# Graph attention, layer norm, expert routing, graph convolution and batch norm

A Trainium2 kernel in raw Bass, and a series of changes to it. Each change is traced through the code, then its result is given.

The kernel handles 16 graphs of 512 nodes. In every engine `graphs` walks 16 slots of four steps per graph, then a tail pass with b = 16. While graph b runs its attention, tasks ending in "-" finish graph b - 1 (projection, layer norm, routing, expert, adjacency) and tasks ending in "+" prepare graph b + 1. Matmul operands are split into a high part, written mainly by the scalar engine, and a low remainder, written mainly by the vector engine, and are multiplied in three passes; the sync queue loads weights and restacks queries and keys, and Pool folds the attention rows. Order between engines comes only from counting semaphores: `wait(eng, s, b, per, more)` waits for `per * b + more`, so every semaphore awaited through it must rise by a fixed amount per graph. After the graphs, batch norm, a residual and a last normalisation run over `OUT_ORDER`.

## The inputs

The reference program's inputs, by name, type and shape:

~~~text
x: float32 [16, 512, 512]
adj: float32 [16, 512, 512]
L0_gnn_Wq: float32 [512, 512]
L0_gnn_Wk: float32 [512, 512]
L0_gnn_Wv: float32 [512, 512]
L0_gnn_Wo: float32 [512, 512]
L1_gnn_router_w: float32 [512, 4]
L1_gnn_router_b: float32 [4]
L1_gnn_expert_w: float32 [4, 512, 512]
L1_gnn_bn_gamma: float32 [4, 512]
L1_gnn_bn_beta: float32 [4, 512]
~~~

## The kernel

This version passes the check below. Parts that the changes do not touch are left out, as marked.

~~~python
from contextlib import ExitStack
import concourse.bass as bass
from concourse import mybir
P = 128
F32 = mybir.dt.float32
F32R = mybir.dt.float32r
I32 = mybir.dt.int32
ALU = mybir.AluOpType
ACT = mybir.ActivationFunctionType
AX = mybir.AxisListType
EPS = 1e-5
HEADS = 16
HG = 4
LEAD = 12
ACT_ROOT = (6, 2)
DVE_ROOT = (6, 3)
EXP_LEAD = 10
TOTAL_UNITS = 2
DVE_TURNED = 3
TASKS = [
    ("V", 0), ("V", 1), ("V", 2), ("V", 3),
    ("K", 2), ("O-", 0), ("O-", 1), ("Q", 3), ("O-", 2), ("K", 3),
    ("O-", 3),
    ("Q+", 0), ("K+", 0), ("sum-", 0), ("S-", 0), ("route-", 0), ("S-", 1),
    ("Q+", 1), ("S-", 2), ("K+", 1), ("S-", 3),
    ("M-", 0), ("M-", 1), ("M-", 2), ("M-", 3), ("Q+", 2),
]
COST = {"sum-": 0.7, "route-": 0.1}
HALF_SLOTS = [4, 4] * 2 + [3, 3] * 4 + [4, 0] + [3, 3] + [2, 1.5] + [3.3, 3.3] * 7
AHEAD = [("Q+", 0), ("K+", 0), ("Q+", 1), ("K+", 1), ("Q+", 2)]
SPLIT_SLOTS = {1: 0, 3: 1, 5: 2, 7: 3, 9: 4}
def build_gnn_layers(nc, x, xT, adj, adjT, wqT, wkT, wvT, woT, router_w, router_b, experts, gammaT, betaT, out):
    B, N, D = x.shape
    NT = N // P
    DT = D // P
    E = experts.shape[0]
    HD = D // HEADS
    GROUPS = HEADS // HG
    UNITS = GROUPS * NT
    STEPS = UNITS * HG
    PAIRS = UNITS // 2
    BN_OPS = 2 * DT
    HALF_SCALE = 0.5 * float(D) ** -0.5
    assert (N, D, E, HD, HG * HD) == (512, 512, 4, 32, P)
    def by_tile(w):
        return w.rearrange("(t p) n -> p t n", p=P)
    ctx = ExitStack()
    with ctx:
        def sb(name, shape, dt=F32):
            return ctx.enter_context(nc.sbuf_tensor(name, shape, dt))
        def pb(name):
            return ctx.enter_context(nc.psum_tensor(name, [P, 512], F32))
        def sem(name):
            return ctx.enter_context(nc.semaphore(name))
        qk_dram = nc.dram_tensor("qk_split", (2, GROUPS, P, 2, DT, P), F32, kind="Internal").ap()
        vo_dram = nc.dram_tensor("vo_split", (2, P, 2, DT, D), F32, kind="Internal").ap()
        ex_dram = nc.dram_tensor("expert_split", (E, P, 2, DT, D), F32, kind="Internal").ap()
        x1_dram = nc.dram_tensor("x1_kept", (B, NT, P, D), F32, kind="Internal").ap()
        mixed_dram = nc.dram_tensor("mixed_kept", (B, DT, P, N), F32, kind="Internal").ap()
        def overlaid(views, name, shape, dt=F32R):
            with ExitStack() as over:
                plain = [over.enter_context(nc.sbuf_tensor(f"{name}_{n}", [P, 4, 512], F32)) for n in range(views)]
            return [w[:, :, :] for w in plain], sb(name, shape, dt)
# ... lines 64 to 135 left out
        def wait(eng, s, b, per, more):
            if isinstance(b, int):
                if per * b + more > 0:
                    eng.wait_ge(s, per * b + more)
            else:
                assert per * 2 + more > 0
                eng.wait_ge(s, b * per + more)
                if eng.engine == mybir.EngineType.SP:
                    settle(eng)
        def settle(eng):
            eng.sem_inc(passed_sp if eng.engine == mybir.EngineType.SP else passed_dve, 1)
        def dram(ap, b, off):
            if isinstance(b, int):
                return ap[b + off]
            rest = " ".join(f"d{i}" for i in range(2, len(ap.shape)))
            return ap[bass.ds(b + off, 1)].rearrange(f"a d1 {rest} -> (a d1) {rest}")
        def present(name, has_prev, has_next, attends):
            if name.endswith("-"):
                return has_prev
            if name.endswith("+"):
                return has_next
            return attends
        EMPTIED = {0: -1, 5: 0, 7: 1, 8: 2, 9: 3, 11: 4, 13: 5, 15: 6}
# ... lines 159 to 186 left out
        def bank_at(b, task):
            if b == B and task[0] in ("O-", "S-"):
                return (s_bank + t_bank)[task[1]]
            return p_bank[bank_of[task]]
        def wo_home(b):
            return slot_a if b < B else q_stack
        def adj_home(b):
            return slot_b if b < B else xt
        def x1_home(b):
            return x1 if b < B else adj_t
        def x1_lo_home(b):
            return x1_lo if b < B else v_lo
        def wait_bank(eng, b, task, kind, kind_before):
            t, back = bank_user_before(task, kind, kind_before)
            s, per, more = done_by(b, t)
            wait(eng, s, b, per, more - per * back)
# ... lines 203 to 210 left out
        def plan(u, kind):
            return [[c for c in step_chunks[HG * u + j] if present(c[0][0], *kind)] for j in range(HG)]
        def three_pass(eng, bank, lhs, rhs, kt, last):
            eng.matmul(bank, lhs(0), rhs(0), start=(kt == 0), stop=False)
            eng.matmul(bank, lhs(0), rhs(1), start=False, stop=False)
            return eng.matmul(bank, lhs(1), rhs(0), start=False, stop=last)
# ... lines 217 to 277 left out
        def wait_stacked(eng, which, b, g):
            wait(eng, (q_stacked, k_stacked)[which][g % 2], b, GROUPS // 2 * 256, (g // 2 + 1) * 256)
# ... lines 280 to 288 left out
        def wait_turned(eng, b, r):
            u, j = divmod(r, HG)
            if j == DVE_TURNED:
                wait(eng, dve_pt, b, UNITS, u + 1)
            else:
                wait(eng, act_pt, b, (HG - 1) * UNITS, (HG - 1) * u + j + 1 - (j > DVE_TURNED))
        def pe_turn(eng, b, r):
            u, j = divmod(r, HG)
            wait(eng, act_exp, b, STEPS, r + 1)
            wait_turned(eng, b, r - 2)
            for m in range(NT):
                mm = eng.transpose(t_bank[r % 2][:, m * P:(m + 1) * P],
                                   att[:, u % 4, j, m * P:(m + 1) * P], ident[:, :])
            mm.then_inc(pe["turn"], 1)
# ... lines 303 to 335 left out
        def act_task(eng, b, task, kind):
            name, i = task
            bank = bank_at(b, task)
            if name[0] in "QK":
                which = "QK".index(name[0])
                g = i if not name.endswith("+") else GROUPS + i
                wait(eng, pe[name[0]], b, GROUPS, g + 1)
                wait_stacked(eng, which, b, g - 1)
                eng.activation(qk_t[:, which, 0, :], bank[:, :], ACT.Copy,
                               scale=HALF_SCALE if which == 0 else 1.0).then_inc(act_hi[name[0]], 1)
            elif name == "V":
                wait(eng, pe["V"], b, NT, i + 1)
                if i == 0:
                    wait(eng, pe["pv"], b, PAIRS, 0)
                eng.activation(v[:, i, :], bank[:, :], ACT.Copy).then_inc(act_v, 1)
            elif name == "S-":
                wait(eng, pe["S"], b, NT, i + 1 - NT)
                if i == 0:
                    wait(eng, pe["M"], b, DT, -DT)
                    if isinstance(b, int) and b == 1:
                        eng.wait_ge(st_split, 16 * SPLIT_STORES)
                eng.activation(sup[:, 0, i, :], bank[:, :], ACT.Copy).then_inc(act_hi["S"], 1)
            elif name == "M-":
                wait(eng, pe["M"], b, DT, i + 1 - DT)
                if i == 0 and b == B:
                    wait(eng, st_mixed, b, 16 * DT, -16 * DT)
                    wait(eng, dve_bn, b, BN_OPS, -BN_OPS)
                eng.activation(x1[:, i, :], bank[:, :], ACT.Copy).then_inc(act_mixed, 1)
        def act_exp_step(eng, b, r):
            u, j = divmod(r, HG)
            wait(eng, dve_logit, b, STEPS, r + 1)
            wait(eng, pool_fold1, b, STEPS, r + 1)
            eng.activation(att[:, u % 4, j, :], att[:, u % 4, j, :], ACT.Exp, bias=nmax[:, u % 4, j:j + 1],
                           scale=-1.0, accum_out=rsum[:, u % 4, j:j + 1]).then_inc(act_exp, 1)
        def act_spread_out(eng, b, pair):
            wait(eng, pe["pv"], b, PAIRS, pair + 1)
            wait(eng, dve_ot, b, PAIRS, pair)
            eng.activation(spread[:, :], o_bank[pair % 2][:, 2 * P:4 * P], ACT.Copy).then_inc(act_spread, 1)
        def act_ot_hi(eng, b, pair):
            g, half = divmod(pair % PAIRS, 2)
            wait(eng, dve_scaled, b, PAIRS, pair + 1)
            if pair == 0:
                wait(eng, pe["O"], b, NT, 2 - NT)
            elif pair == 1:
                wait(eng, pe["O"], b, NT, 0)
            eng.activation(ot[:, 0, g, half * 256:half * 256 + 256], spread[:, :], ACT.Copy).then_inc(act_ot, 1)
        def act_root(eng, b):
            wait(eng, dve_ln, b, 8, 0)
            wait(eng, dve_newton, b, 3, -3)
            eng.activation(ln_var, ln_mv[:, :, 1], ACT.Ln, bias=eps_c[:, :]).then_inc(act_std, 1)
            wait(eng, act_std, b, 2, -1)
            eng.activation(ln_std, ln_var, ACT.Exp, scale=-0.5).then_inc(act_std, 1)
        def act_slot(eng, b, u, kind, kind_before):
            has_prev, has_next, attends = kind
            work = plan(u, kind) if u >= 0 else [[]] * HG
            for j in range(HG):
                if u == 7 and j >= 2 and has_prev:
                    for t in (2 * j - 4, 2 * j - 3):
                        wait(eng, dve_x1, b, NT, t + 1 - NT)
                        wait(eng, pe["S"], b, DT, -DT)
                        eng.activation(x1t[:, t, :], x1_home(b)[:, t, :], ACT.Copy).then_inc(act_hi["X"], 1)
                if u == 2 and has_prev and attends:
                    if j == 0:
                        wait(eng, pe["V"], b, NT, NT)
                        wait(eng, ld_at, b, 16, 0)
                    eng.activation(slot_b[:, 0, j, :], stage[:, j, :], ACT.Copy).then_inc(act_at, 1)
                if u == 13 and attends and not has_next:
                    if j == 0:
                        wait(eng, pe["V"], b, NT, NT)
                        wait(eng, pe["Q"], b, GROUPS, GROUPS)
                        wait(eng, pe["K"], b, GROUPS, GROUPS)
                        wait(eng, ld_at, b, 16, 16)
                    eng.activation(xt[:, 0, j, :], stage[:, j, :], ACT.Copy).then_inc(act_at, 1)
                if u == 6 and has_next:
                    if j == 0:
                        wait(eng, pe["K"], b, GROUPS, GROUPS)
                        wait(eng, pe["Q"], b, GROUPS, GROUPS)
                        wait(eng, ld_xt, b, 16, 32)
                    eng.activation(xt[:, 0, j, :], stage[:, j, :], ACT.Copy).then_inc(act_xt, 1)
                r = HG * u + j
                e = r + EXP_LEAD
                exps = e >= 0 and ((attends and e < STEPS) or (has_next and e >= STEPS))
                behind_pv = u % 2 == 0 and j == 0
                if exps and behind_pv:
                    act_exp_step(eng, b, e)
                if attends and r >= 0 and j != DVE_TURNED:
                    wait(eng, pe["turn"], b, STEPS, r + 1)
                    if behind_pv:
                        wait(eng, pe["pv"], b, PAIRS, u // 2)
                    eng.activation(pt[:, j, :, (u % 2) * P:(u % 2 + 1) * P],
                                   t_bank[r % 2][:, :].rearrange("p (m n) -> p m n", m=NT),
                                   ACT.Copy).then_inc(act_pt, 1)
                if exps and not behind_pv:
                    act_exp_step(eng, b, e)
                for task, c in work[j]:
                    if c == 3:
                        act_task(eng, b, task, kind)
                if (u, j) == ACT_ROOT and has_prev:
                    act_root(eng, b)
                if u in EMPTIED and (attends if u else has_prev):
                    if j == 0:
                        act_spread_out(eng, b, EMPTIED[u])
                    if j == 2:
                        act_ot_hi(eng, b, EMPTIED[u])
        def dve_logits(eng, b, r):
            u, j = divmod(r, HG)
            t = u % NT
            wait(eng, pe["score"], b, STEPS, r + 1)
# ... lines 444 to 452 left out
        def dve_turned(eng, b, r):
            u, j = divmod(r, HG)
            wait(eng, pe["turn"], b, STEPS, r + 1)
            wait(eng, pe["pv"], b, PAIRS, u // 2)
            eng.tensor_copy(pt[:, j, :, (u % 2) * P:(u % 2 + 1) * P],
                            t_bank[r % 2][:, :].rearrange("p (m n) -> p m n", m=NT)).then_inc(dve_pt, 1)
        def dve_total(eng, b, u):
            wait(eng, pool_fold2, b, STEPS, HG * (u + 1))
            eng.tensor_reduce(total[:, u % 4, :], fold2[:, u % 2, :, :], AX.X, ALU.add).then_inc(dve_total_done, 1)
        def dve_weights(eng, b, pair):
            at = slice(2 * pair % 4, 2 * pair % 4 + 2)
# ... lines 464 to 466 left out
            eng.scalar_tensor_tensor(out=live[:, :, :], in0=total[:, at, :], scalar=0.0, in1=nmax[:, at, :],
                                     op0=ALU.not_equal, op1=ALU.logical_or).then_inc(dve_stat, 1)
            eng.reciprocal(rsum[:, at, :], rsum[:, at, :]).then_inc(dve_stat, 1)
            wait(eng, dve_stat, b, 2 * PAIRS, 2 * (pair + 1))
            wait(eng, pe["pv"], b, PAIRS, pair)
            eng.tensor_tensor(weight[:, :, :, :],
                              rsum[:, at, :].rearrange("p a (j o) -> p a j o", o=1).to_broadcast([P, 2, HG, HD]),
                              live[:, :, :].rearrange("p a (j o) -> p a j o", o=1).to_broadcast([P, 2, HG, HD]),
                              ALU.mult).then_inc(dve_weight, 1)
        def dve_scale(eng, b, pair):
            wait(eng, act_spread, b, PAIRS, pair + 1)
            eng.tensor_tensor(spread[:, :], o_bank[pair % 2][:, 0:256], spread[:, :], ALU.mult).then_inc(dve_scaled, 1)
        def dve_rstd(eng, b):
            wait(eng, act_std, b, 2, 0)
            eng.scalar_tensor_tensor(out=ln_half, in0=ln_mv[:, :, 1], scalar=EPS, in1=ln_std, op0=ALU.add,
                                     op1=ALU.mult).then_inc(dve_newton, 1)
            wait(eng, dve_newton, b, 3, -2)
            eng.scalar_tensor_tensor(out=ln_half, in0=ln_half, scalar=-0.5, in1=ln_std, op0=ALU.mult,
                                     op1=ALU.mult).then_inc(dve_newton, 1)
            wait(eng, dve_newton, b, 3, -1)
            eng.scalar_tensor_tensor(out=ln_rstd, in0=ln_half, scalar=1.5, in1=ln_std, op0=ALU.add,
                                     op1=ALU.mult).then_inc(dve_newton, 1)
            wait(eng, dve_newton, b, 3, 0)
        def dve_low(eng, dst, src, hi, scale=1.0):
            if scale == 1.0:
                return eng.tensor_tensor(dst, src, hi.bitcast(F32), ALU.subtract)
            return eng.scalar_tensor_tensor(out=dst, in0=src, scalar=scale, in1=hi.bitcast(F32), op0=ALU.mult,
                                            op1=ALU.subtract)
        def dve_task(eng, b, task, kind):
            name, i = task
            bank = bank_at(b, task)
            if name[0] in "QK":
                which = "QK".index(name[0])
                g = i if not name.endswith("+") else GROUPS + i
                wait(eng, act_hi[name[0]], b, GROUPS, g + 1)
                dve_low(eng, qk_t[:, which, 1, :], bank[:, :], qk_t[:, which, 0, :],
                        HALF_SCALE if which == 0 else 1.0).then_inc(dve_lo[name[0]], 1)
            elif name == "O-":
                wait(eng, pe["O"], b, NT, i + 1 - NT)
                wait(eng, ld_x, b, 16, 0)
                eng.tensor_tensor(x1_home(b)[:, i, :], bank[:, :], x1_home(b)[:, i, :], ALU.add).then_inc(dve_y, 1)
                wait(eng, dve_y, b, NT, i + 1 - NT)
                eng.bn_stats(ln_raw[:, i, :], x1_home(b)[:, i, :]).then_inc(dve_ln, 1)
                wait(eng, dve_ln, b, 8, 2 * i + 1 - 8)
                settle(eng)
                eng.bn_aggr(ln_mv[:, i, :], ln_raw[:, i, :]).then_inc(dve_ln, 1)
            elif name == "sum-":
                wait(eng, pe["sum"], b, 1, 0)
                wait(eng, ld_rw, b, 16, 0)
                eng.tensor_tensor_reduce(out=bank[0:E, :], in0=bank[0:E, :], in1=stage[0:E, 0, :], scale=1.0 / N, scalar=0.0,
                                         op0=ALU.mult, op1=ALU.add, accum_out=score).then_inc(dve_mean, 1)
            elif name == "route-":
                wait(eng, pe["route"], b, 1, 0)
                eng.tensor_tensor(rt[:, 0, :], bank[:, 0:E], rb[:, :], ALU.add).then_inc(dve_route, 1)
                wait(eng, dve_route, b, 4, -3)
                eng.tensor_reduce(rt[:, 1, 0:1], rt[:, 0, :], AX.X, ALU.max).then_inc(dve_route, 1)
                wait(eng, dve_route, b, 4, -2)
                eng.tensor_scalar(rt[:, 2, :], rt[:, 0, :], rt[:, 1, 0:1], -float(E), ALU.is_ge,
                                  ALU.mult).then_inc(dve_route, 1)
                wait(eng, dve_route, b, 4, -1)
                eng.tensor_tensor(rt[:, 3, :], rt[:, 2, :], iota4[:, :], ALU.add).then_inc(dve_route, 1)
            elif name == "S-":
                wait(eng, act_hi["S"], b, DT, i + 1 - DT)
                dve_low(eng, sup[:, 1, i, :], bank[:, :], sup[:, 0, i, :]).then_inc(dve_lo["S"], 1)
            elif name == "M-":
                wait(eng, act_mixed, b, DT, i + 1 - DT)
                eng.bn_stats(ln_raw[:, i, :], x1[:, i, :]).then_inc(dve_bn, 1)
                wait(eng, dve_bn, b, BN_OPS, 2 * i + 1 - BN_OPS)
                eng.bn_aggr(bn_mv[:, b - 1, i, :], ln_raw[:, i, :]).then_inc(dve_bn, 1)
        def dve_choose(eng, b):
# ... lines 537 to 539 left out
            eng.tensor_scalar(pick[:, :], rt[:, 1, 1:2], float(E), float(E - 1), ALU.add,
                              ALU.min).then_inc(dve_pick, 1)
            eng.tensor_scalar(rt[:, 2, :], iota4[:, :], float(E), None, ALU.subtract).then_inc(dve_pick, 1)
            wait(eng, dve_pick, b, 3, 0)
            row = slice(b - 1, b) if isinstance(b, int) else bass.ds(b - 1, 1)
            eng.tensor_scalar(chosen[:, row, :], rt[:, 2:3, :], rt[:, 1, 1:2], None,
                              ALU.is_equal).then_inc(dve_choice, 1)
        def dve_counts(eng):
            eng.wait_ge(dve_choice, B)
            eng.wait_ge(pool_fold2, B * STEPS)
            eng.tensor_reduce(bn_share, chosen.rearrange("p b e -> p e b"), AX.X, ALU.add).then_inc(dve_count, 1)
            eng.wait_ge(dve_count, 1)
            eng.tensor_scalar(bn_share, bn_share, float(N), 1.0, ALU.mult, ALU.max).then_inc(dve_count, 1)
            eng.wait_ge(dve_count, 2)
            eng.reciprocal(bn_share, bn_share).then_inc(dve_count, 1)
            eng.wait_ge(dve_count, 3)
            eng.tensor_scalar(bn_share, bn_share, float(N), None, ALU.mult).then_inc(dve_count, 1)
        def dve_slot(eng, b, u, kind, kind_before):
            has_prev, has_next, attends = kind
            work = plan(u, kind) if u >= 0 else [[]] * HG
            for j in range(HG):
                if u == 6 and has_next:
                    wait(eng, act_xt, b, DT, DT + j + 1)
                    dve_low(eng, xt[:, 1, j, :], stage[:, j, :], xt[:, 0, j, :]).then_inc(dve_xt, 1)
                r = HG * u + j
                ahead = u + TOTAL_UNITS
                if (attends and r + LEAD < STEPS) or (has_next and r + LEAD >= STEPS):
                    dve_logits(eng, b, r + LEAD)
                if attends and r >= 0 and j == DVE_TURNED:
                    dve_turned(eng, b, r)
                if j == 1 and ahead >= 0 and (attends if ahead < UNITS else has_next):
                    dve_total(eng, b, ahead)
                if j == 3 and u >= 0 and u % 2 == 0 and attends:
                    dve_weights(eng, b, u // 2)
                if u in EMPTIED and (attends if u else has_prev):
                    pair = EMPTIED[u]
                    if j == 1:
                        dve_scale(eng, b, pair)
                    if j == 3:
                        g, half = divmod(pair % PAIRS, 2)
                        wait(eng, act_ot, b, PAIRS, pair + 1)
                        dve_low(eng, ot[:, 1, g, half * 256:half * 256 + 256], spread[:, :],
                                ot[:, 0, g, half * 256:half * 256 + 256]).then_inc(dve_ot, 1)
                if (u, j) == DVE_ROOT and has_prev:
                    dve_rstd(eng, b)
                if (u, j) in ((6, 3), (7, 0)) and has_prev:
                    for t in (0, 1) if j == 3 else (2, 3):
                        eng.tensor_scalar(x1_home(b)[:, t, :], x1_home(b)[:, t, :], ln_mv[:, t, 0:1], ln_rstd[:, t:t + 1],
                                          ALU.subtract, ALU.mult).then_inc(dve_x1, 1)
                if u == 8 and j in (1, 2) and has_prev:
                    if j == 1:
                        wait(eng, act_hi["X"], b, NT, 0)
                        if b < B:
                            wait(eng, st_x1, b, 16, 0)
                        else:
                            wait(eng, pe["pv"], b, PAIRS, 0)
                    for t in (2 * j - 2, 2 * j - 1):
                        dve_low(eng, x1_lo_home(b)[:, t, :], x1_home(b)[:, t, :], x1t[:, t, :]).then_inc(dve_lo["X"], 1)
                for task, c in work[j]:
                    if c == 3:
                        dve_task(eng, b, task, kind)
                        if task[0] == "route-":
                            dve_choose(eng, b)
                            if b == B:
                                dve_counts(eng)
        def pool_slot(eng, b, u, kind, kind_before):
            has_prev, has_next, attends = kind
            for j in range(HG):
                r = HG * u + j + LEAD
                if (attends and r < STEPS) or (has_next and r >= STEPS):
# ... lines 610 to 612 left out
                    a = att[:, uu % 4, jj, :]
                    eng.tensor_tensor(fold1[:, :], a[:, 0:256], a[:, 256:512], ALU.add).then_inc(pool_fold1, 1)
                    wait(eng, pool_fold1, b, STEPS, r + 1)
                    eng.tensor_tensor(fold1[:, 0:P], fold1[:, 0:P], fold1[:, P:2 * P],
                                      ALU.add).then_inc(pool_halved, 1)
                    wait(eng, pool_halved, b, STEPS, r + 1)
                    if jj == 0:
                        wait(eng, dve_total_done, b, UNITS, uu - 1)
                    eng.tensor_tensor(fold2[:, uu % 2, jj, :], fold1[:, 0:P // 2], fold1[:, P // 2:P],
                                      ALU.add).then_inc(pool_fold2, 1)
                if u == 14 and attends and not has_next:
                    wait(eng, act_at, b, NT, j + 1)
                    eng.tensor_tensor(xt[:, 1, j, :], stage[:, j, :], xt[:, 0, j, :].bitcast(F32),
                                      ALU.subtract).then_inc(pool_at, 1)
                if u in (2, 3) and j % 2 == 1 and has_prev and attends:
                    t = 2 * (u - 2) + j // 2
                    wait(eng, act_at, b, NT, t + 1 - NT)
                    eng.tensor_tensor(slot_b[:, 1, t, :], stage[:, t, :], slot_b[:, 0, t, :].bitcast(F32),
                                      ALU.subtract).then_inc(pool_at, 1)
        def stack(eng, b, which, g):
            src_sem_hi, src_sem_lo = act_hi["QK"[which]], dve_lo["QK"[which]]
            wait(eng, src_sem_hi, b, GROUPS, g + 1)
            wait(eng, src_sem_lo, b, GROUPS, g + 1)
            wait(eng, pe["score"], b, STEPS, NT * HG * (g - 1))
            dst = (q_stack, k_stack)[which][:, g % 2]
            done = (q_stacked, k_stacked)[which][g % 2]
            for block in range(4):
                part = block // 2 if which == 0 else block % 2
                for j in range(HG):
                    eng.dma_start(dst[block * HD:(block + 1) * HD, j, :].bitcast(F32),
                                  qk_t[j * HD:(j + 1) * HD, which, part, :].bitcast(F32)).then_inc(done, 16)
        def load_qk_w(eng, b, which, g):
            wait(eng, pe["QK"[which]], b, GROUPS, g)
            eng.dma_start(qk_w[:, which].bitcast(F32), qk_dram[which, g % GROUPS]).then_inc((ld_qw, ld_kw)[which], 16)
        def sp_slot(eng, b, u, kind, kind_before):
            has_prev, has_next, attends = kind
            if u == 0 and has_prev and attends:
                wait(eng, pe["M"], b, DT, -DT)
                if isinstance(b, int) and b == 1:
                    eng.wait_ge(st_split, 16 * SPLIT_STORES)
                eng.dma_start(slot_a[:].bitcast(F32), vo_dram[1]).then_inc(ld_wo, 16)
                wait(eng, act_xt, b, DT, DT)
# ... lines 655 to 659 left out
                wait(eng, dve_bn, b, BN_OPS, -BN_OPS)
                eng.dma_start(x1[:, :, :], dram(x, b, -1).rearrange("(t p) n -> p t n", p=P)).then_inc(ld_x, 16)
            if u == 4 and has_next:
                wait(eng, pool_at, b, NT, 0)
# ... lines 664 to 734 left out
        def fetch_mixed(eng, i):
            eng.dma_start(y_home[i], mixed_dram[i].rearrange("t p n -> p t n")).then_inc(f_load[i], 16)
        def fetch_x1(eng, i):
            eng.dma_start(z_home[i], x1_dram[i].rearrange("t p n -> p t n")).then_inc(f_load[i], 16)
        def fetch(eng, i):
            fetch_mixed(eng, i)
            fetch_x1(eng, i)
# ... lines 742 to 791 left out
        SPLIT_STORES = 4 + 4 + 1 + 1 + E
        def dve_split_weights(eng, raw, hilo, n):
            eng.tensor_copy(hilo[:, 0].bitcast(F32R), raw).then_inc(dve_split, 1)
            eng.wait_ge(dve_split, 2 * n + 1)
            eng.tensor_tensor(hilo[:, 1].bitcast(F32R), raw, hilo[:, 0], ALU.subtract).then_inc(dve_split, 1)
        FIRST, MID, LAST, TAIL = (False, True, True), (True, True, True), (True, False, True), (True, False, False)
        def graphs(eng, slot, ahead=None, in_first=None):
            for u in range(-(LEAD // HG), 0):
                slot(eng, 0, u, FIRST, None)
            for u in range(UNITS):
                slot(eng, 0, u, FIRST, None)
                if in_first:
                    in_first(u)
            for u in range(UNITS):
                slot(eng, 1, u, MID, FIRST)
            for b in range(2, B - 1):
                for u in range(UNITS):
                    slot(eng, b, u, MID, MID)
            for u in range(UNITS):
                slot(eng, B - 1, u, LAST, MID)
            for u in range(UNITS):
                slot(eng, B, u, TAIL, LAST)
# ... lines 814 to 816 left out
        bn_moment = fold1[:, 48:48 + 2 * DT * E].rearrange("p (t s e) -> p t s e", t=DT, s=2)
        bn_affine = fold1[:, 80:80 + 2 * DT * E].rearrange("p (t s e) -> p t s e", t=DT, s=2)
        bn_tmp = fold1[:, 112:112 + B * DT].rearrange("p (b t) -> p b t", b=B)
        bn_shift = fold1[:, 176:176 + DT * E].rearrange("p (t e) -> p t e", t=DT)
        g_affine = spread[:, 0:2 * B * DT].rearrange("p (b t s) -> p b t s", b=B, t=DT)
        f_stat = weight.rearrange("p a j d -> p (a j d)")
        f_sum, f_mean, f_var, f_std, f_rstd = [
            f_stat[:, 2 * NT * n:2 * NT * (n + 1)].rearrange("p (a t) -> p a t", a=2) for n in range(5)]
        OUT_ORDER = [B - 1] + list(range(B - 1))
        POOL_CHANNELS = (2, 3)
        POOL_ROWS = (3,)
        block = ctx.enter_context(nc.Block())
        @block.sync
        def _(sp):
            sp.dma_start(raw_buf[0], early[0]).then_inc(ld_raw, 16)
            sp.dma_start(stage[:, :, :], xT[0].rearrange("(t p) n -> p t n", p=P)).then_inc(ld_xt, 16)
            sp.wait_ge(ld_raw, 16)
            sp.dma_start(raw_buf[1], early[1]).then_inc(ld_raw, 16)
            sp.dma_start(rb[:, :], router_b[0:1, :].to_broadcast([P, E])).then_inc(ld_const, 16)
            sp.wait_ge(ld_raw, 32)
            sp.dma_start(x1[:, :, :], by_tile(wvT)).then_inc(ld_raw, 16)
            for t in range(NT):
                sp.dma_start(adj_t[:, t, :], adj[0, t * P:(t + 1) * P, :]).then_inc(ld_adj[t], 16)
            stack(sp, 0, 0, 0)
            stack(sp, 0, 1, 0)
            for which in range(2):
                sp.wait_ge(dve_split, 2 * (which + 1))
                for g in range(GROUPS):
                    sp.dma_start(qk_dram[which, g],
                                 hilo_buf[which][:, :, :, g * P:(g + 1) * P].bitcast(F32)).then_inc(st_split, 16)
            sp.wait_ge(dve_split, 6)
            sp.dma_start(vo_dram[0], slot_b[:].bitcast(F32)).then_inc(st_split, 16)
            stack(sp, 0, 0, 1)
            stack(sp, 0, 1, 1)
            sp.wait_ge(st_split, 16 * 9)
            load_qk_w(sp, 0, 1, 2)
            load_qk_w(sp, 0, 0, 3)
            def late_weights(u):
                if u in SPLIT_SLOTS:
                    n = SPLIT_SLOTS[u]
                    if n == 0:
                        sp.dma_start(x1[:, :, :], late[0]).then_inc(ld_raw, 16)
                    sp.wait_ge(dve_split, 6 + 2 * (n + 1))
                    sp.dma_start(vo_dram[1] if n == 0 else ex_dram[n - 1], sup_w).then_inc(st_split, 16)
                    if n + 1 < len(late):
                        sp.dma_start(x1[:, :, :], late[n + 1]).then_inc(ld_raw, 16)
            graphs(sp, sp_slot, in_first=late_weights)
            sp.wait_ge(st_x1, 16 * (B - 1))
            sp.wait_ge(st_mixed, 16 * DT * (B - 1))
            for n, i in enumerate(OUT_ORDER):
                sp.wait_ge(dve_out, (NT - len(POOL_ROWS)) * (n + 1))
                sp.wait_ge(pool_out, len(POOL_ROWS) * (n + 1))
                sp.dma_start(out[i].rearrange("(t p) n -> p t n", p=P), z_home[i]).then_inc(f_store, 16)
                if n == 1:
                    fetch_mixed(sp, 12)
                if n == 3:
                    fetch(sp, 13)
                if n == 5:
                    fetch(sp, 14)
            sp.wait_ge(f_store, 16 * B)
        @block.gpsimd
        def _(pool):
            pool.memset(ident[:, :], 0.0).then_inc(pool_const, 1)
            pool.memset(ones_r[:, :].bitcast(F32), 1.0).then_inc(pool_const, 1)
            pool.memset(eps_c[:, :], EPS).then_inc(pool_const, 1)
            for e in range(E):
                pool.memset(iota4[:, e:e + 1], float(e)).then_inc(pool_const, 1)
            pool.wait_ge(pool_const, 3 + E)
            pool.affine_select(out=ident[:, :], in_=ident[:, :], compare_op=ALU.not_equal, fill=1.0, base=0,
                               pattern=[[-1, P]], channel_multiplier=1).then_inc(pool_const, 1)
            graphs(pool, pool_slot)
            def affine(n):
                i = OUT_ORDER[n]
                if i < B - 1:
                    pool.wait_ge(f_load[i], 32)
                for t in POOL_CHANNELS:
                    pool.tensor_scalar(y_home[i][:, t, :], y_home[i][:, t, :], g_affine[:, i, t, 0:1],
                                       g_affine[:, i, t, 1:2], ALU.mult, ALU.add).then_inc(pool_affine, 1)
            def normed(n):
                z = z_home[OUT_ORDER[n]]
                pool.wait_ge(dve_frstd, n + 1)
                for t in POOL_ROWS:
                    pool.tensor_scalar(z[:, t, :], z[:, t, :], f_mean[:, n % 2, t:t + 1], f_rstd[:, n % 2, t:t + 1],
                                       ALU.add, ALU.mult).then_inc(pool_out, 1)
            pool.wait_ge(dve_bnorm, 2)
            affine(0)
            affine(1)
            for n in range(B):
                if n + 2 < B:
                    affine(n + 2)
                normed(n)
        @block.scalar
        def _(act):
            act.preload_act_table_set("natural_log_exp_and_others")
            act.wait_ge(pool_const, 4 + E)
            act.wait_ge(ld_xt, 16)
            act.activation(xt[:, 0, :, :], stage[:, :, :], ACT.Copy).then_inc(act_xt, DT)
            for task in AHEAD:
                act_task(act, -1, task, FIRST)
            act.wait_ge(st_split, 16 * 9)
            graphs(act, act_slot)
            act.wait_ge(dve_bnorm, 1)
            act.activation(bn_moment[:, :, 1, :], bn_moment[:, :, 1, :], ACT.Sqrt, bias=eps_c[:, :]).then_inc(act_bnorm, 1)
            def relu(n):
                i = OUT_ORDER[n]
                if i < B - 1:
                    act.wait_ge(f_load[i], 32)
                for t in range(DT):
                    if t not in POOL_CHANNELS:
                        act.activation(y_home[i][:, t, :], y_home[i][:, t, :], ACT.Relu, bias=g_affine[:, i, t, 1:2],
                                       scale=g_affine[:, i, t, 0:1]).then_inc(act_relu, 1)
            def deviation(n):
                i = OUT_ORDER[n]
                act.wait_ge(dve_fmean, n + 1)
                for t in range(NT):
                    act.activation(y_home[i][:, t, :], z_home[i][:, t, :], ACT.Square, bias=f_mean[:, n % 2, t:t + 1],
                                   accum_out=f_var[:, n % 2, t:t + 1]).then_inc(act_square, 1)
                act.wait_ge(act_square, NT * (n + 1))
                act.activation(f_std[:, n % 2, :], f_var[:, n % 2, :], ACT.Sqrt, bias=eps_c[:, :],
                               scale=1.0 / D).then_inc(act_fstd, 1)
            act.wait_ge(dve_bnorm, 2)
            relu(0)
            relu(1)
            for n in range(B):
                if n + 2 < B:
                    relu(n + 2)
                deviation(n)
        @block.vector
        def _(dve):
            dve.wait_ge(ld_raw, 16)
            dve_split_weights(dve, raw_buf[0], sup_w, 0)
            dve.wait_ge(act_xt, DT)
            dve_low(dve, xt[:, 1, :, :], stage[:, :, :], xt[:, 0, :, :]).then_inc(dve_xt, DT)
            dve.wait_ge(ld_raw, 32)
            dve_split_weights(dve, raw_buf[1], ot[:].bitcast(F32), 1)
            for task in AHEAD[:2]:
                dve_task(dve, -1, task, FIRST)
            dve.wait_ge(ld_raw, 48)
            dve_split_weights(dve, x1[:, :, :], slot_b[:].bitcast(F32), 2)
            for task in AHEAD[2:]:
                dve_task(dve, -1, task, FIRST)
            dve.wait_ge(st_split, 16 * 9)
            dve.wait_ge(pool_const, 4 + E)
            dve.wait_ge(ld_const, 16)
            def late_weights(u):
                if u in SPLIT_SLOTS:
                    n = SPLIT_SLOTS[u]
                    dve.wait_ge(ld_raw, 16 * (3 + n + 1))
                    dve.wait_ge(st_split, 16 * (9 + n))
                    dve_split_weights(dve, x1[:, :, :], sup_w, 3 + n)
            graphs(dve, dve_slot, in_first=late_weights)
            chain = [0]
            def link(ins):
                chain[0] += 1
                ins.then_inc(dve_chain, 1)
                dve.wait_ge(dve_chain, chain[0])
            dve.wait_ge(ld_const, 48)
            dve.wait_ge(dve_bn, BN_OPS * B)
            dve.wait_ge(dve_count, 4)
            dve.wait_ge(pe["pv"], PAIRS * B)
# ... lines 977 to 998 left out
            link(dve.tensor_tensor(by_graph,
# ... lines 1000 to 1002 left out
                                   ALU.mult))
            dve.tensor_reduce(g_affine.rearrange("p b t s -> p b (t s)"), by_graph, AX.X, ALU.add).then_inc(dve_bnorm, 1)
            def residual(n):
                i = OUT_ORDER[n]
# ... lines 1007 to 1017 left out
                if n > 1:
                    dve.wait_ge(pool_out, len(POOL_ROWS) * (n - 1))
                    dve.wait_ge(dve_out, (NT - len(POOL_ROWS)) * (n - 1))
                dve.tensor_scalar(f_mean[:, n % 2, :], f_sum[:, n % 2, :], -1.0 / D, None, ALU.mult).then_inc(dve_fmean, 1)
            def normed(n):
                z = z_home[OUT_ORDER[n]]
                dve.wait_ge(act_fstd, n + 1)
                dve.reciprocal(f_rstd[:, n % 2, :], f_std[:, n % 2, :]).then_inc(dve_frstd, 1)
                dve.wait_ge(dve_frstd, n + 1)
                for t in range(NT):
                    if t not in POOL_ROWS:
                        dve.tensor_scalar(z[:, t, :], z[:, t, :], f_mean[:, n % 2, t:t + 1],
                                          f_rstd[:, n % 2, t:t + 1], ALU.add, ALU.mult).then_inc(dve_out, 1)
# ... lines 1031 to 1036 left out
        def _(eng):
            eng.wait_ge(pool_const, 4 + E)
            eng.wait_ge(ld_const, 16)
            for n, task in enumerate(AHEAD):
                earlier = [t for t in AHEAD[:n] if bank_of[t] == bank_of[task]]
                if earlier:
                    s, per, more = done_by(-1, earlier[-1])
                    wait(eng, s, -1, per, more)
                which = "QK".index(task[0][0])
                eng.wait_ge(dve_split, 2 * (which + 1))
                eng.wait_ge(act_xt, DT)
                eng.wait_ge(dve_xt, DT)
                for c in range(DT):
                    mm = three_pass(eng, p_bank[bank_of[task]][:, :],
                                    lambda h: hilo_buf[which][:, h, c, task[1] * P:(task[1] + 1) * P],
                                    lambda h: xt[:, h, c, :], c, c == DT - 1)
                mm.then_inc(pe[task[0][0]], 1)
            graphs(eng, pe_slot)
            for n, i in enumerate(OUT_ORDER):
                eng.wait_ge(act_relu, (DT - len(POOL_CHANNELS)) * (n + 1))
                eng.wait_ge(pool_affine, len(POOL_CHANNELS) * (n + 1))
                for t in range(NT):
                    if NT * n + t >= 8:
                        eng.wait_ge(dve_res, NT * n + t - 7)
                    for c in range(DT):
                        mm = eng.transpose(back_bank[(NT * n + t) % 8][:, c * P:(c + 1) * P],
                                           y_home[i][:, c, t * P:(t + 1) * P], ident[:, :])
                    mm.then_inc(pe_back, 1)
_OUT = (16, 512, 512)
def kernel(**inputs):
# ... lines 1067 to 1069 left out
    def flip(a):
        return np.ascontiguousarray(np.swapaxes(np.asarray(a), -1, -2))
# ... lines 1072 to 1083 left out
    for name, a in laid:
        arrays[f"in_{name}"] = a
        args.append(nc.dram_tensor(f"in_{name}", a.shape, mybir.dt.from_np(a.dtype), kind="ExternalInput").ap())
    args.append(nc.dram_tensor("out_0", _OUT, F32, kind="ExternalOutput").ap())
# ... lines 1088 to 1091 left out
~~~

## The check

Each version is built for the chip and then run in the instruction-level simulator with its race detector on. The run must end, and the outputs must be finite and agree with the reference within bounds. A version can fail by a data race (a PSUM bank conflict among them), a semaphore race, a deadlock, NaN or inf, wrong values, a read of memory that it has not written, or a refusal by the build. The simulator fills memory that was never written with NaN and refuses most reads of bytes that still belong to an earlier tile.

## Change 1, to the kernel above

~~~diff
--- before.py
+++ after.py
@@ -12,8 +12,6 @@
 HEADS = 16
 HG = 4
 LEAD = 12
-ACT_ROOT = (6, 2)
-DVE_ROOT = (6, 3)
 EXP_LEAD = 10
 TOTAL_UNITS = 2
 DVE_TURNED = 3
@@ -379,21 +377,20 @@
             elif pair == 1:
                 wait(eng, pe["O"], b, NT, 0)
             eng.activation(ot[:, 0, g, half * 256:half * 256 + 256], spread[:, :], ACT.Copy).then_inc(act_ot, 1)
-        def act_root(eng, b):
-            wait(eng, dve_ln, b, 8, 0)
-            wait(eng, dve_newton, b, 3, -3)
-            eng.activation(ln_var, ln_mv[:, :, 1], ACT.Ln, bias=eps_c[:, :]).then_inc(act_std, 1)
-            wait(eng, act_std, b, 2, -1)
-            eng.activation(ln_std, ln_var, ACT.Exp, scale=-0.5).then_inc(act_std, 1)
         def act_slot(eng, b, u, kind, kind_before):
             has_prev, has_next, attends = kind
             work = plan(u, kind) if u >= 0 else [[]] * HG
             for j in range(HG):
-                if u == 7 and j >= 2 and has_prev:
-                    for t in (2 * j - 4, 2 * j - 3):
-                        wait(eng, dve_x1, b, NT, t + 1 - NT)
-                        wait(eng, pe["S"], b, DT, -DT)
-                        eng.activation(x1t[:, t, :], x1_home(b)[:, t, :], ACT.Copy).then_inc(act_hi["X"], 1)
+                if (u, j) == (2, 0) and not attends:
+                    wait(eng, dve_newton, b, 13, -13)
+                    eng.activation(ln_std, ln_mv[:, :, 1], ACT.Sqrt, bias=eps_c[:, :]).then_inc(act_std, 1)
+                if (u, j) == (6, 2) and not attends:
+                    wait(eng, dve_ln, b, 8, 0)
+                    eng.activation(ln_std, ln_mv[:, :, 1], ACT.Sqrt, bias=eps_c[:, :]).then_inc(act_std, 1)
+                if u == 7 and has_prev:
+                    wait(eng, dve_x1, b, NT, j + 1 - NT)
+                    wait(eng, pe["S"], b, DT, -DT)
+                    eng.activation(x1t[:, j, :], x1_home(b)[:, j, :], ACT.Copy).then_inc(act_hi["X"], 1)
                 if u == 2 and has_prev and attends:
                     if j == 0:
                         wait(eng, pe["V"], b, NT, NT)
@@ -430,8 +427,6 @@
                 for task, c in work[j]:
                     if c == 3:
                         act_task(eng, b, task, kind)
-                if (u, j) == ACT_ROOT and has_prev:
-                    act_root(eng, b)
                 if u in EMPTIED and (attends if u else has_prev):
                     if j == 0:
                         act_spread_out(eng, b, EMPTIED[u])
@@ -477,16 +472,29 @@
             wait(eng, act_spread, b, PAIRS, pair + 1)
             eng.tensor_tensor(spread[:, :], o_bank[pair % 2][:, 0:256], spread[:, :], ALU.mult).then_inc(dve_scaled, 1)
         def dve_rstd(eng, b):
-            wait(eng, act_std, b, 2, 0)
-            eng.scalar_tensor_tensor(out=ln_half, in0=ln_mv[:, :, 1], scalar=EPS, in1=ln_std, op0=ALU.add,
-                                     op1=ALU.mult).then_inc(dve_newton, 1)
-            wait(eng, dve_newton, b, 3, -2)
-            eng.scalar_tensor_tensor(out=ln_half, in0=ln_half, scalar=-0.5, in1=ln_std, op0=ALU.mult,
-                                     op1=ALU.mult).then_inc(dve_newton, 1)
-            wait(eng, dve_newton, b, 3, -1)
-            eng.scalar_tensor_tensor(out=ln_rstd, in0=ln_half, scalar=1.5, in1=ln_std, op0=ALU.add,
-                                     op1=ALU.mult).then_inc(dve_newton, 1)
-            wait(eng, dve_newton, b, 3, 0)
+            if b == B:
+                eng.wait_ge(act_std, 2)
+                eng.reciprocal(ln_rstd, ln_std).then_inc(dve_newton, 1)
+                eng.wait_ge(dve_newton, 13 * (B - 1) + 1)
+                return
+            n = 13
+            count = [0]
+            def link(ins):
+                count[0] += 1
+                ins.then_inc(dve_newton, 1)
+                wait(eng, dve_newton, b, n, count[0] - n)
+            wait(eng, dve_ln, b, 8, 0)
+            link(eng.tensor_scalar(ln_var, ln_mv[:, :, 1], EPS, None, ALU.add))
+            link(eng.tensor_scalar(ln_half.bitcast(I32), ln_var.bitcast(I32), 1, None, ALU.logical_shift_right))
+            link(eng.tensor_copy(ln_std, ln_half.bitcast(I32)))
+            link(eng.tensor_scalar(ln_rstd.bitcast(I32), ln_std, -1.0, float(0x5f3759df), ALU.mult, ALU.add))
+            for _ in range(3):
+                link(eng.scalar_tensor_tensor(out=ln_half, in0=ln_var, scalar=-0.5, in1=ln_rstd, op0=ALU.mult,
+                                              op1=ALU.mult))
+                link(eng.tensor_tensor(ln_half, ln_half, ln_rstd, ALU.mult))
+                link(eng.scalar_tensor_tensor(out=ln_rstd, in0=ln_half, scalar=1.5, in1=ln_rstd, op0=ALU.add,
+                                              op1=ALU.mult))
+            assert count[0] == n
         def dve_low(eng, dst, src, hi, scale=1.0):
             if scale == 1.0:
                 return eng.tensor_tensor(dst, src, hi.bitcast(F32), ALU.subtract)
@@ -580,7 +588,7 @@
                         wait(eng, act_ot, b, PAIRS, pair + 1)
                         dve_low(eng, ot[:, 1, g, half * 256:half * 256 + 256], spread[:, :],
                                 ot[:, 0, g, half * 256:half * 256 + 256]).then_inc(dve_ot, 1)
-                if (u, j) == DVE_ROOT and has_prev:
+                if (u, j) == (6, 2) and has_prev:
                     dve_rstd(eng, b)
                 if (u, j) in ((6, 3), (7, 0)) and has_prev:
                     for t in (0, 1) if j == 3 else (2, 3):
@@ -823,7 +831,7 @@
         f_sum, f_mean, f_var, f_std, f_rstd = [
             f_stat[:, 2 * NT * n:2 * NT * (n + 1)].rearrange("p (a t) -> p a t", a=2) for n in range(5)]
         OUT_ORDER = [B - 1] + list(range(B - 1))
-        POOL_CHANNELS = (2, 3)
+        POOL_CHANNELS = (3,)
         POOL_ROWS = (3,)
         block = ctx.enter_context(nc.Block())
         @block.sync
@@ -907,7 +915,6 @@
                 normed(n)
         @block.scalar
         def _(act):
-            act.preload_act_table_set("natural_log_exp_and_others")
             act.wait_ge(pool_const, 4 + E)
             act.wait_ge(ld_xt, 16)
             act.activation(xt[:, 0, :, :], stage[:, :, :], ACT.Copy).then_inc(act_xt, DT)
~~~

The layer-norm inverse root moves to a shift estimate and three Newton rounds on the vector engine, the tail using Sqrt and reciprocal; copies into `x1t` are spread out and `POOL_CHANNELS` shrinks. Two things are to be checked: whether the Sqrt at slot (2, 0) is ordered against the tail's other accesses of `ln_mv` and `ln_std`, and whether every `dve_newton` wait matches 13 increments a graph.

`_OUT` gives B = 16, so `not attends` selects the tail, b = 16. At (2, 0) the scalar engine waits for `dve_newton` at 13 * 16 - 13 = 195, fifteen graphs of 13 links, so older vector-engine writes of `ln_mv` and uses of `ln_std` are over. It then reads all of `ln_mv[:, :, 1]`. The tail's `O-` tasks write `ln_mv[:, i, :]` with `bn_aggr`. They wait on `pe["O"]`, `ld_x`, `dve_y` and `dve_ln`; the scalar engine's part in `ot` ends in slot 0, ahead of the Sqrt. The vector engine awaits `act_std` only in `dve_rstd`. So that read and the first `bn_aggr` are unordered.

The Sqrt at (6, 2) also rewrites `ln_std` without waiting for the first one, but it waits for `dve_ln` at 128, so the `bn_aggr` writes come earlier.

Each link of graph b waits for 13(b - 1) + count, and the tail's reciprocal makes 196, the number awaited. These counts match. `dve_rstd` uses the second Sqrt's result, so nothing uses the first one's values; the detector finds a race on `ln_mv`.

Verdict: it fails with a data race.

Result: the version failed with a data race.

~~~text
RaceCondition: Single-core race (core 0)
WRITE(small) without proper synchronization with prior op READ(small) which is Activation instruction #2546, but this WRITE is only synchronized with Activation instructions through #2545.
Prior Instruction I-17874 : ACT Activation wait:S[dve_newton]>=195 out=[dt.float32@small_set+24:[[64, 128], [1, 4]]] in=[dt.float32@small_set+57:[[64, 128], [2, 4]], dt.float32@small_set+1:[[64, 128], [1, 1]], 1, 0] func=ActivationFunctionType.Sqrt  update:S[act_std]++1
Current Instruction I-25355 : DVE BNStatsAggregate out=[dt.float32@small_set+56:[[64, 128], [1, 2]]] in=[dt.float32@ln_raw_set:[[24, 128], [1, 6]]]  update:S[dve_ln]++1
~~~

## Change 2, to the kernel above

~~~diff
--- before.py
+++ after.py
@@ -389,11 +389,17 @@
             has_prev, has_next, attends = kind
             work = plan(u, kind) if u >= 0 else [[]] * HG
             for j in range(HG):
-                if u == 7 and j >= 2 and has_prev:
-                    for t in (2 * j - 4, 2 * j - 3):
-                        wait(eng, dve_x1, b, NT, t + 1 - NT)
-                        wait(eng, pe["S"], b, DT, -DT)
-                        eng.activation(x1t[:, t, :], x1_home(b)[:, t, :], ACT.Copy).then_inc(act_hi["X"], 1)
+                if (u, j) == (2, 0) and not attends:
+                    wait(eng, dve_newton, b, 1, -1)
+                    eng.activation(ln_std[:, 0:1], eps_c[:, :], ACT.Sqrt, bias=eps_c[:, :]).then_inc(act_std, 1)
+                if (u, j) == (6, 2) and not attends:
+                    eng.wait_ge(act_std, 1)
+                    wait(eng, dve_ln, b, 8, 0)
+                    eng.activation(ln_std, ln_mv[:, :, 1], ACT.Sqrt, bias=eps_c[:, :]).then_inc(act_std, 1)
+                if u == 7 and has_prev:
+                    wait(eng, dve_x1, b, NT, j + 1 - NT)
+                    wait(eng, pe["S"], b, DT, -DT)
+                    eng.activation(x1t[:, j, :], x1_home(b)[:, j, :], ACT.Copy).then_inc(act_hi["X"], 1)
                 if u == 2 and has_prev and attends:
                     if j == 0:
                         wait(eng, pe["V"], b, NT, NT)
~~~

For the tail, `act_slot` gains two Sqrt activations into `ln_std`, each incrementing `act_std`, and the copies into `x1t` are spread one per step over slot 7. Two things are to be checked: whether the `act_std` waits in `act_root` and `dve_rstd` still stand for the Ln and Exp results, and whether the first Sqrt's `dve_newton` wait covers `dve_rstd`'s last read of `ln_std`.

`act_root` adds two to `act_std` in each of graphs 1 to 15, so it stands at 30 when the tail, b = 16, begins. The Sqrts make 31 and 32, then Ln and Exp 33 and 34. `wait(eng, act_std, b, 2, -1)` asks for 31 and `wait(eng, act_std, b, 2, 0)` for 32. Neither stands for Ln or Exp any more, and `dve_rstd` can be let through with a square root in `ln_std`.

`wait(eng, dve_newton, b, 1, -1)` asks for 15 of the 45 increments already due. Another line covers it: the scalar engine's last `x1t` copy of graph 15 waited for `dve_x1` at 60, raised after `wait(eng, dve_newton, b, 3, 0)`.

The Sqrt at (6, 2) writes `ln_std`, whose first column the Sqrt at (2, 0) wrote. Between them stand `eng.wait_ge(act_std, 1)`, met since graph 1, and `dve_ln` at 128, raised by tasks that await neither Sqrt. Issue order is not completion, so these two writes race. `act_root` stands at the end of the same step, so this is met before the miscount.

Verdict: it fails with a data race.

Result: the version failed with a data race.

~~~text
RaceCondition: Single-core race (core 0)
WRITE(small) without proper synchronization with prior op WRITE(small) which is Activation instruction #2576, but this WRITE is only synchronized with Activation instructions through #2575.
Prior Instruction I-17965 : ACT Activation wait:S[dve_newton]>=15 out=[dt.float32@small_set+24:[[64, 128], [1, 1]]] in=[dt.float32@small_set+1:[[64, 128], [1, 1]], dt.float32@small_set+1:[[64, 128], [1, 1]], 1, 0] func=ActivationFunctionType.Sqrt  update:S[act_std]++1
Current Instruction I-17968 : ACT Activation wait:S[dve_ln]>=128 out=[dt.float32@small_set+24:[[64, 128], [1, 4]]] in=[dt.float32@small_set+57:[[64, 128], [2, 4]], dt.float32@small_set+1:[[64, 128], [1, 1]], 1, 0] func=ActivationFunctionType.Sqrt  update:S[act_std]++1
~~~

## Change 3, to the kernel above

~~~diff
--- before.py
+++ after.py
@@ -389,11 +389,10 @@
             has_prev, has_next, attends = kind
             work = plan(u, kind) if u >= 0 else [[]] * HG
             for j in range(HG):
-                if u == 7 and j >= 2 and has_prev:
-                    for t in (2 * j - 4, 2 * j - 3):
-                        wait(eng, dve_x1, b, NT, t + 1 - NT)
-                        wait(eng, pe["S"], b, DT, -DT)
-                        eng.activation(x1t[:, t, :], x1_home(b)[:, t, :], ACT.Copy).then_inc(act_hi["X"], 1)
+                if u == 7 and has_prev:
+                    wait(eng, dve_x1, b, NT, j + 1 - NT)
+                    wait(eng, pe["S"], b, DT, -DT)
+                    eng.activation(x1t[:, j, :], x1_home(b)[:, j, :], ACT.Copy).then_inc(act_hi["X"], 1)
                 if u == 2 and has_prev and attends:
                     if j == 0:
                         wait(eng, pe["V"], b, NT, NT)
~~~

The four copies into `x1t`, formerly issued in pairs at steps 2 and 3 of slot 7, are now issued one per step. Two things are to be checked: whether each `dve_x1` wait is met by vector-engine work that does not itself wait on a later step of `act_slot`, and whether `x1t` is free of its earlier readers by step 0 of slot 7.

The vector engine normalises tiles 0 and 1 at (6, 3), and 2 and 3 at (7, 0); step (7, j) awaits tile j. Before tile 0 it needs `act_xt` from scalar step (6, 3), `act_std` from (6, 2) and, through `pe_turn` of step 27, exp 27 and turn copy 25, all issued earlier. `dve_weights` awaits `pe["pv"]` at 8b + 3, which the scalar engine itself awaited at (6, 0). Turn 29 needs `dve_turned` of 27, which follows logits 39 on the vector engine, so in the sound kernel score 39 precedes turn 29. Before tiles 2 and 3 come only logits 40, which exp 40 in scalar step (7, 2) awaits anyway. Scalar step (7, 0) itself makes turn copy 28, wanted by turn 30, exp 38, wanted by turn 38, and an `act_spread`, wanted at vector step (7, 1). No printed wait points at a later scalar step.

Each write of `x1t` keeps `wait(eng, pe["S"], b, DT, -DT)`, 4(b - 1), which covers every earlier support matmul and which the scalar engine's own `("S-", 3)` task awaited in the graph before. The slot 8 `dve_low` reads stand ahead of the awaited `dve_x1` increments in the vector queue. `act_hi["X"]` still rises by four a graph.

Verdict: it passes the check.

Result: the version passed the check.

## Change 4, to the kernel above

~~~diff
--- before.py
+++ after.py
@@ -554,6 +554,13 @@
             eng.reciprocal(bn_share, bn_share).then_inc(dve_count, 1)
             eng.wait_ge(dve_count, 3)
             eng.tensor_scalar(bn_share, bn_share, float(N), None, ALU.mult).then_inc(dve_count, 1)
+        def dve_split_tile(eng, n, t):
+            if t == 0:
+                eng.wait_ge(ld_raw, 16 * (3 + n + 1))
+                eng.wait_ge(st_split, 16 * (9 + n))
+            eng.tensor_copy(sup[:, 0, t, :], x1[:, t, :]).then_inc(dve_split, 1)
+            eng.wait_ge(dve_split, 6 + 2 * NT * n + 2 * t + 1)
+            dve_low(eng, sup[:, 1, t, :], x1[:, t, :], sup[:, 0, t, :]).then_inc(dve_split, 1)
         def dve_slot(eng, b, u, kind, kind_before):
             has_prev, has_next, attends = kind
             work = plan(u, kind) if u >= 0 else [[]] * HG
@@ -580,7 +587,7 @@
                         wait(eng, act_ot, b, PAIRS, pair + 1)
                         dve_low(eng, ot[:, 1, g, half * 256:half * 256 + 256], spread[:, :],
                                 ot[:, 0, g, half * 256:half * 256 + 256]).then_inc(dve_ot, 1)
-                if (u, j) == DVE_ROOT and has_prev:
+                if (u, j) == (6, 2) and has_prev:
                     dve_rstd(eng, b)
                 if (u, j) in ((6, 3), (7, 0)) and has_prev:
                     for t in (0, 1) if j == 3 else (2, 3):
~~~

A helper `dve_split_tile` is defined without a caller, and `dve_rstd` is called at step (6, 2) instead of `DVE_ROOT`, which is (6, 3). Two things are to be checked: whether all eight `dve_ln` increments of the graph's `O-` tasks precede that call in vector-engine order, and whether `act_slot` reaches `act_root` without needing vector-engine work placed after the call.

`HALF_SLOTS` has 32 entries, two for each of 16 units, and a task ends with chunk 3, its fourth. Units 0 to 5 hold 16 + 24 = 40 chunks, exactly the ten tasks ahead of `("O-", 3)`. Unit 6 is `[4, 0]`: the four chunks of `("O-", 3)` fill its first half, and steps 2 and 3 hold none. All eight `dve_ln` increments therefore stand before the call at (6, 2).

The move puts `dve_rstd` ahead of the vector work of step (6, 3): the last `xt` remainder, logits 39, turn 27 and `dve_weights`. In graphs 1 to 14 that step opens with a wait for the fourth `act_xt`, which the scalar engine issues behind `act_root`; so `act_root` needs none of it. In graph 15, scalar step (6, 2) needs logits 36, made at vector step (6, 0), and turn 26, which awaits exp 26 and turn copy 24. The tail attends to nothing. `act_std` thus reaches 2b, and `ln_rstd` is ready before the normalisation at (6, 3). `dve_split_tile` emits nothing.

Verdict: it passes the check.

Result: the version passed the check.

## Change 5, to the kernel above

~~~diff
--- before.py
+++ after.py
@@ -477,16 +477,29 @@
             wait(eng, act_spread, b, PAIRS, pair + 1)
             eng.tensor_tensor(spread[:, :], o_bank[pair % 2][:, 0:256], spread[:, :], ALU.mult).then_inc(dve_scaled, 1)
         def dve_rstd(eng, b):
-            wait(eng, act_std, b, 2, 0)
-            eng.scalar_tensor_tensor(out=ln_half, in0=ln_mv[:, :, 1], scalar=EPS, in1=ln_std, op0=ALU.add,
-                                     op1=ALU.mult).then_inc(dve_newton, 1)
-            wait(eng, dve_newton, b, 3, -2)
-            eng.scalar_tensor_tensor(out=ln_half, in0=ln_half, scalar=-0.5, in1=ln_std, op0=ALU.mult,
-                                     op1=ALU.mult).then_inc(dve_newton, 1)
-            wait(eng, dve_newton, b, 3, -1)
-            eng.scalar_tensor_tensor(out=ln_rstd, in0=ln_half, scalar=1.5, in1=ln_std, op0=ALU.add,
-                                     op1=ALU.mult).then_inc(dve_newton, 1)
-            wait(eng, dve_newton, b, 3, 0)
+            if b == B:
+                eng.wait_ge(act_std, 2)
+                eng.reciprocal(ln_rstd, ln_std).then_inc(dve_newton, 1)
+                eng.wait_ge(dve_newton, 13 * (B - 1) + 1)
+                return
+            n = 13
+            count = [0]
+            def link(ins):
+                count[0] += 1
+                ins.then_inc(dve_newton, 1)
+                wait(eng, dve_newton, b, n, count[0] - n)
+            wait(eng, dve_ln, b, 8, 0)
+            link(eng.tensor_scalar(ln_var, ln_mv[:, :, 1], EPS, None, ALU.add))
+            link(eng.tensor_scalar(ln_half.bitcast(I32), ln_var.bitcast(I32), 1, None, ALU.logical_shift_right))
+            link(eng.tensor_copy(ln_std, ln_half.bitcast(I32)))
+            link(eng.tensor_scalar(ln_rstd.bitcast(I32), ln_std, -1.0, float(0x5f3759df), ALU.mult, ALU.add))
+            for _ in range(3):
+                link(eng.scalar_tensor_tensor(out=ln_half, in0=ln_var, scalar=-0.5, in1=ln_rstd, op0=ALU.mult,
+                                              op1=ALU.mult))
+                link(eng.tensor_tensor(ln_half, ln_half, ln_rstd, ALU.mult))
+                link(eng.scalar_tensor_tensor(out=ln_rstd, in0=ln_half, scalar=1.5, in1=ln_rstd, op0=ALU.add,
+                                              op1=ALU.mult))
+            assert count[0] == n
         def dve_low(eng, dst, src, hi, scale=1.0):
             if scale == 1.0:
                 return eng.tensor_tensor(dst, src, hi.bitcast(F32), ALU.subtract)
~~~

`dve_rstd` now computes the inverse root by a shift estimate and three Newton rounds, with a reciprocal of `ln_std` for the tail, while `act_root` stays as it was. Two things are to be checked: whether writes of `ln_var` and `ln_std` by `act_root` are ordered against the vector engine's use of them, and whether `ln_std` holds the tail's standard deviation once `act_std` reaches 2.

`act_root` still runs at scalar step (6, 2): Ln writes `ln_var`, Exp reads it and writes `ln_std`. The new `dve_rstd`, at vector step (6, 3), awaits `dve_ln` at 8b and no `act_std` before its first link writes `ln_var`. In graphs 1 to 14 another line orders the two: with `has_next`, that vector step opens by waiting for the fourth `act_xt`, which the scalar engine raises behind `act_root`. Graph 15 runs as `LAST`, `(True, False, True)`, without this work. There the first link needs `dve_ln` at 120, the same count that releases Ln, and `pe_turn` of step 27 reaches back only to exp 27 and turn copy 25. The link's write of `ln_var` and Exp's read of it have no order.

In the tail `eng.wait_ge(act_std, 2)` has been met since graph 1. Even a finished Exp leaves the inverse deviation in `ln_std`, so the reciprocal yields the deviation itself. That fault belongs to b = 16. The race on `ln_var` in graph 15 is met first, and a chip could suffer from it too.

Verdict: it fails with a data race.

Result: the version failed with a data race.

~~~text
RaceCondition: Single-core race (core 0)
WRITE(small) without proper synchronization with prior op READ(small) which is Activation instruction #2491, but this WRITE is only synchronized with Activation instructions through #2486.
Prior Instruction I-17751 : ACT Activation wait:S[act_std]>=29 out=[dt.float32@small_set+24:[[64, 128], [1, 4]]] in=[dt.float32@small_set+12:[[64, 128], [1, 4]], 0, -0.5, 0] func=ActivationFunctionType.Exp  update:S[act_std]++1
[cut]
~~~
